# A change to a kernel

A Trainium2 kernel in Tile for eight cores. Each change is traced through the code before it is run; then its result is given, and at the end why.

## The inputs

From the reference program:

~~~python
kernel_name = 'mk_sandwich_d1_jaxref_r8_e9c993'
~~~

The reference program's inputs, by name, type and shape, before any split over the cores:

~~~text
L0_attn_x: bfloat16 [16, 512, 128]
L0_attn_wq_lat: bfloat16 [128, 32]
L0_attn_wk_lat: bfloat16 [128, 32]
L0_attn_wv_lat: bfloat16 [128, 32]
L0_attn_wq_heads: bfloat16 [32, 128]
L0_attn_wk_heads: bfloat16 [32, 128]
L0_attn_wv_heads: bfloat16 [32, 128]
L0_attn_w_proj: bfloat16 [128, 128]
L0_attn_b_proj: bfloat16 [128]
L0_ffn_Ws1: bfloat16 [128, 512]
L0_ffn_bs1: bfloat16 [512]
L0_ffn_Ws2: bfloat16 [256, 128]
L0_ffn_bs2: bfloat16 [128]
L0_ffn_We1: bfloat16 [12, 128, 768]
L0_ffn_be1: bfloat16 [12, 768]
L0_ffn_We2: bfloat16 [12, 384, 128]
L0_ffn_be2: bfloat16 [12, 128]
L0_ffn_Wr: bfloat16 [128, 12]
L0_ffn_br: bfloat16 [12]
~~~

## The kernel

This version passes the check below.

~~~python
import concourse.bass as bass
import concourse.tile as tile
from concourse import mybir
BF = mybir.dt.bfloat16
F16 = mybir.dt.float16
F32 = mybir.dt.float32
U32 = mybir.dt.uint32
I16 = mybir.dt.int16
ACTF = mybir.ActivationFunctionType
ALU = mybir.AluOpType
AX = mybir.AxisListType
RD = 4
NS = 1024
WIN = [min(512, NS // (r + 1)) for r in range(12)]
CAP = [320, 216, 170, 160, 148, 128, 112, 96, 88, 80, 72, 64]
ES = 768 + 384
ET = mybir.EngineType
def input_shard_spec():
    return {"L0_attn_x": (("core_a", "core_b", "hbm"), None, None)}
def kernel(tc, ins, outs):
    nc = tc.nc
    out = outs[0]
    V, G, S, T = nc.vector, nc.gpsimd, nc.scalar, nc.tensor
    SC = 1.0 / (8.0 ** 0.5)
    EPS = 1e-5
    with tc.sbuf_pool(name="const", bufs=1) as cp, tc.sbuf_pool(name="work", bufs=2) as wp, \
            tc.sbuf_pool(name="pp", bufs=5) as ppool, \
            tc.psum_pool(name="ps_m", bufs=2) as ps_m:
        cm_s, cm_y = tc.psum_pool(name="ps_s", bufs=2), tc.psum_pool(name="ps_y", bufs=1)
        ps_s, ps_y = cm_s.__enter__(), cm_y.__enter__()
        S.preload_act_table_set("natural_log_exp_and_others")
        x = cp.tile([128, 8, 128], BF, name="x")
        lat = cp.tile([128, 96], BF, name="lat")
        hd, hdv = cp.tile([64, 128], BF, name="hd"), cp.tile([32, 128], BF, name="hdv")
        hds = [hd, hd, hdv]
        xin = lambda b: ins["L0_attn_x"][b, :, :].rearrange("(h p t) c -> p h (t c)", h=2, t=2)
        xh = lambda b: x[:, 4 * b:4 * b + 4, :].rearrange("p (h t) c -> p h (t c)", h=2)
        nc.sync.dma_start(out=xh(0)[:, 0], in_=xin(0)[:, 0])
        ld = lambda e, i, n: (e.dma_start(out=lat[:, 32 * i:32 * i + 32], in_=ins[f"L0_attn_w{n}_lat"][:, :]),
                              e.dma_start(out=hd[32 * i:32 * i + 32, :] if i < 2 else hdv[:], in_=ins[f"L0_attn_w{n}_heads"][:, :]))
        ld(nc.scalar, 0, "q")
        ld(nc.sync, 1, "k")
        nc.sync.dma_start(out=xh(0)[:, 1], in_=xin(0)[:, 1])
        ld(nc.sync, 2, "v")
        nc.sync.dma_start(out=xh(1), in_=xin(1))
        wproj = cp.tile([128, 128], BF, name="wproj")
        nc.sync.dma_start(out=wproj[:], in_=ins["L0_attn_w_proj"][:, :])
        bproj = cp.tile([128, 128], BF, name="bproj")
        nc.sync.dma_start(out=bproj[:], in_=ins["L0_attn_b_proj"][:].rearrange("(o c) -> o c", o=1).broadcast_to([128, 128]))
        wraw = cp.tile([128, 524], BF, name="wraw")
        wall = cp.tile([128, 12, ES], BF, name="wall")
        wflat = wall[:].rearrange("p e h -> p (e h)")
        brow = cp.tile([128, 524], BF, name="brow")
        brs = [wp.tile([128, 8, 512], BF, name="Pw")[:].rearrange("p a b -> p (a b)")[:, 0:2304] for _ in range(2)]
        be = ins["L0_ffn_be1"][:, :].rearrange("(o e) h -> o e h", o=1)
        one = lambda a: a.rearrange("(o c) -> o c", o=1)
        nc.sync.dma_start(out=wraw[0:127, 0:512], in_=ins["L0_ffn_Ws1"][0:127, :])
        nc.sync.dma_start(out=wraw[0:127, 512:524], in_=ins["L0_ffn_Wr"][0:127, :])
        nc.sync.dma_start(out=wraw[127:128, 0:512], in_=one(ins["L0_ffn_bs1"][:]))
        nc.sync.dma_start(out=wraw[127:128, 512:524], in_=one(ins["L0_ffn_br"][:]))
        nc.sync.dma_start(out=wall[127:128, :, 0:768], in_=be)
        ws2 = cp.tile([128, 2, 128], BF, name="ws2")
        nc.sync.dma_start(out=ws2[:], in_=ins["L0_ffn_Ws2"][:, :].rearrange("(k p) d -> p k d", p=128))
        b2 = cp.tile([128, 128], BF, name="b2")
        gT = [cp.tile([128, 512], BF, name=f"gT{b}") for b in range(2)]
        for e in range(0, 12, 3):
            nc.sync.dma_start(out=wall[0:127, e:e + 3, 0:768],
                              in_=ins["L0_ffn_We1"][e:e + 3, 0:127, :].rearrange("e p h -> p e h"))
        for k in range(3):
            nc.sync.dma_start(out=wall[:, :, 768 + 128 * k:896 + 128 * k], in_=ins["L0_ffn_We2"][:, 128 * k:128 * k + 128, :].rearrange("e p d -> p e d"))
        identb = cp.tile([128, 128], BF, name="identb")
        ident = cp.tile([128, 128], F16, name="ident")
        ones = cp.tile([128, 128], BF, name="ones")
        tri = cp.tile([128, 128], BF, name="tri")
        mq = cp.tile([128, 8], F32, name="mq")
        epsc = cp.tile([128, 1], F32, name="epsc")
        nhalf = cp.tile([128, 8], F32, name="nhalf")
        onesj = cp.tile([128, 4, 32], BF, name="onesj")
        wpe = cp.tile([128, 128], BF, name="wpe")
        u32 = lambda ap: ap.bitcast(U32)
        vp, xg = [], []
        for b in range(2):
            vp.append(cp.tile([128, 4, 16, 32], BF, name=f"vp{b}"))
            xg.append(cp.tile([128, NS + 512], F16, name=f"xg{b}"))
        man = tc.manual_schedule(engines={ET.PE, ET.Activation, ET.DVE, ET.Pool})
        man.__enter__()
        V.memset(onesj[:], 0.0)
        V.memset(wpe[:], 0.0)
        G.memset(ones[:], 1.0)
        G.affine_select(out=identb[:], in_=ones[:], pattern=[[1, 128]], compare_op=ALU.is_equal, fill=0.0, base=0, channel_multiplier=-1)
        V.memset(epsc[:], EPS)
        V.memset(nhalf[:], -0.5)
        for j in range(4):
            V.memset(onesj[:, j, 8 * j:8 * j + 8], 1.0)
        V.memset(vp[0][:], 0.0)
        V.tensor_copy(out=ident[:], in_=identb[:])
        V.tensor_reduce(out=mq[:], in_=identb[:].rearrange("p (i j d) -> p j i d", i=2, j=8), axis=AX.XY, op=ALU.add)
        def warm(n):
            pm = ps_m.tile([128, 2, 128], F32, name="pm", tag="m")
            for _ in range(n):
                T.matmul(pm[:], lhsT=wpe[:], rhs=wpe[:].unsqueeze(1).broadcast_to([128, 2, 128]), start=True, stop=True)
        iota12 = cp.tile([128, 12], F32, name="iota12")
        iota_s = cp.tile([128, NS], F16, name="iota_s")
        info0 = cp.tile([128, 4], F32, name="info0")
        eoff = cp.tile([128, 12], F32, name="eoff")
        def late_consts():
            G.memset(u32(b2[:]), 0)
            nc.sync.dma_start(out=b2[0:12, :], in_=ins["L0_ffn_be2"][:, :])
            nc.sync.dma_start(out=b2[12:13, :], in_=one(ins["L0_ffn_bs2"][:]))
            G.memset(u32(brow[96:128, :]), 0)
            for t_ in brs:
                G.memset(u32(t_[96:128]), 0)
            G.memset(u32(vp[1][:].rearrange("p a b c -> p (a b c)")), 0)
            G.affine_select(out=tri[:], in_=ones[:], pattern=[[1, 128]], compare_op=ALU.is_gt, fill=0.0, base=0, channel_multiplier=-1)
            G.iota(iota12[:], pattern=[[1, 12]], base=0, channel_multiplier=0, allow_small_or_imprecise_dtypes=True)
            G.iota(iota_s[:], pattern=[[1, NS]], base=0, channel_multiplier=0, allow_small_or_imprecise_dtypes=True)
            G.iota(info0[:], pattern=[[128, 4]], base=0, channel_multiplier=1, allow_small_or_imprecise_dtypes=True)
            G.iota(eoff[:], pattern=[[ES, 12]], base=0, channel_multiplier=0, allow_small_or_imprecise_dtypes=True)
            for b in range(2):
                G.memset(u32(gT[b][:]), 0)
                G.memset(u32(xg[b][:, NS:]), 0)
            nc.sync.dma_start(out=brow[0:127, 0:512], in_=ins["L0_ffn_Ws1"][127:128, :].broadcast_to([127, 512]))
            nc.sync.dma_start(out=brow[0:127, 512:524], in_=ins["L0_ffn_Wr"][127:128, :].broadcast_to([127, 12]))
        ws1 = cp.tile([128, 524], F16, name="ws1")
        wall16 = wflat.bitcast(F16).rearrange("p (e h) -> p e h", e=12)
        def fold_weights():
            V.tensor_tensor(out=ws1[:], in0=wraw[:], in1=brow[:], op=ALU.subtract)
            for e in range(0, 12, 3):
                r3 = lambda a: a.rearrange("p (e h) -> p e h", e=3)
                br_ = brs[(e // 3) % 2]
                nc.sync.dma_start(out=r3(br_[0:127]), in_=ins["L0_ffn_We1"][e:e + 3, 127:128, :].rearrange("e p h -> p e h").broadcast_to([127, 3, 768]))
                yield
                V.tensor_tensor(out=wall16[:, e:e + 3, 0:768], in0=wall[:, e:e + 3, 0:768], in1=r3(br_), op=ALU.subtract)
        def drain(g):
            for _ in g:
                pass
        def ln_stats(src, n, tag, act=False):
            st = wp.tile([128, n, 6], F32, name="st", tag="st" + tag)
            mv = wp.tile([128, n, 2], F32, name="mv", tag="mv" + tag)
            rs = wp.tile([128, n], F32, name="rs", tag="rs" + tag)
            for t in range(n):
                V.bn_stats(out=st[:, t, :], in_=src(t))
            for t in range(n):
                V.bn_aggr(out=mv[:, t, :], in_=st[:, t, :])
            if act:
                S.activation(out=rs[:], in_=mv[:, :, 1], func=ACTF.Ln, bias=epsc[:])
                S.activation(out=rs[:], in_=rs[:], func=ACTF.Exp, scale=-0.5)
            else:
                V.tensor_scalar(out=rs[:], in0=mv[:, :, 1], scalar1=EPS, scalar2=None, op0=ALU.add)
                G.tensor_tensor(out=rs[:], in0=rs[:], in1=nhalf[:, 0:n], op=ALU.pow)
            return mv, rs
        def normalized(src, mv, rs, xn, t0, n):
            for t in range(n):
                V.tensor_scalar(out=xn[:, t0 + t, :], in0=src(t), scalar1=mv[:, t, 0:1], scalar2=rs[:, t:t + 1], op0=ALU.subtract, op1=ALU.mult)
        mine = cp.tile([128, 8, 128], BF, name="mine")
        x1 = cp.tile([128, 8, 128], F32, name="x1")
        wqkv = cp.tile([128, 384], F16, name="wqkv")
        def qkv_weights(i0, i1):
            rows = slice(32 * i0, 32 * i1)
            n = 32 * (i1 - i0)
            pt = ps_m.tile([96, 128], BF, name="pm", tag="m")
            T.transpose(pt[0:n], lat[:, rows], identb[:])
            latT = wp.tile([64, 128], BF, name="latT")
            warm(1)
            V.tensor_copy(out=latT[0:n], in_=pt[0:n])
            pw = ps_s.tile([128, 2, 512], F32, name="s_ps") if i0 == 0 else ps_m.tile([128, 1, 512], F32, name="pm", tag="m")
            for i in range(i1 - i0):
                T.matmul(pw[:, i, 0:128], lhsT=latT[32 * i:32 * i + 32, :], rhs=hds[i0 + i][32 * i:32 * i + 32, :], start=True, stop=True, tile_position=(32 * i, 0))
            S.copy(out=wqkv[:, 128 * i0:128 * i1].rearrange("p (a c) -> p a c", c=128), in_=pw[:, 0:i1 - i0, 0:128])
        def qkv(b, h, st):
            src = lambda t: x[:, 4 * b + 2 * h + t, :]
            first = b + h == 0
            mv, rs = ln_stats(src, 2, "a", act=(b == 0))
            yield
            xn = wp.tile([128, 2, 128], F16, name="xna")
            normalized(src, mv, rs, xn, 0, 2)
            yield
            pT = ps_m.tile([128, 2, 128], F16, name="pm", tag="m")
            for t in range(2):
                T.transpose(pT[:, t, :], xn[:, t, :], ident[:])
            xT = wp.tile([128, 256], F16, name="xTa")
            V.tensor_copy(out=xT[:].rearrange("c (p t) -> c p t", t=2), in_=pT[:].rearrange("c t p -> c p t"))
            yield
            if h == 0:
                st["qm"] = wp.tile([128, 8, 512], F16, name="qm")
                st["kT"] = wp.tile([128, 512], F16, name="kT")
            qs = slice(256 * h, 256 * h + 256)
            qm, kT = st["qm"], st["kT"]
            pq = ps_m.tile([128, 2, 256], F32, name="pm", tag="m")
            for i in range(2):
                T.matmul(pq[:, i, :], lhsT=wqkv[:, 128 * i:128 * i + 128], rhs=xT[:], start=True, stop=True)
            masks = (0, 1, 4, 5, 2, 3, 6, 7)
            if first:
                for j in masks[:2]:
                    S.activation(out=qm[:, j, qs], in_=pq[:, 0, :], func=ACTF.Copy, scale=mq[:, j:j + 1])
                masks = masks[2:]
            V.tensor_copy(out=kT[:, qs], in_=pq[:, 1, :])
            qT = wp.tile([128, 512], F16, name="qT", tag="qT")
            V.tensor_copy(out=qT[:, 0:256], in_=pq[:, 0, :])
            for j in masks:
                V.tensor_scalar(out=qm[:, j, qs], in0=qT[:, 0:256], scalar1=mq[:, j:j + 1], scalar2=None, op0=ALU.mult)
            yield
            pv = ps_m.tile([128, 2, 128], F32, name="pm", tag="m")
            for t in range(2):
                T.matmul(pv[:, t, :], lhsT=xT[:, 128 * t:128 * t + 128], rhs=wqkv[:, 256:384], start=True, stop=True)
            pv5 = pv[:].rearrange("p t (i j d) -> p t i j d", i=4, j=4)
            for j in range(4):
                V.tensor_copy(out=vp[b][:, 2 * h:2 * h + 2, j::4, 8 * j:8 * j + 8], in_=pv5[:, :, :, j, :])
        GROUPS = [[(j, 0, 256 * (j % 2), 0, 256) for j in jj] for jj in ((0, 1), (2, 3))]
        GROUPS += [[(j, 1, 128 * j, 128, 128) for j in range(4)]]
        GROUPS += [[(j, kb, 256 * kb, 256, 256) for kb in (0, 1)] for j in range(4)]
        GROUPS += [[(j, 2, 256 * (j % 2), 256, 256) for j in jj] for jj in ((0, 1), (2, 3))]
        GROUPS += [[(j, 3, 128 * j, 384, 128) for j in range(4)]]
        NG, NA = len(GROUPS), 3
        def s_mm(b, st, u):
            segs, sp = GROUPS[u // 2], u % 2
            s_ps = ps_s.tile([128, 2, 512], F32, name="s_ps")
            for (j, kb, co, q0, n) in segs:
                for s in range(2):
                    hs = slice(64 * s, 64 * s + 64)
                    T.matmul(s_ps[:, s, co:co + n], lhsT=st["kT"][hs, 128 * kb:128 * kb + 128],
                             rhs=st["qm"][hs, 4 * sp + j, q0:q0 + n], start=True, stop=True, tile_position=(64 * s, 0))
            st["s", u] = s_ps
        def softexp(b, st, u):
            segs = GROUPS[u // 2]
            P = ppool.tile([128, 2, 512], BF, name="P")
            S.activation(out=P[:], in_=st.pop(("s", u))[:], func=ACTF.Exp, scale=SC)
            kb = segs[0][1]
            v_ = None
            if kb in (1, 3) and len(segs) == 4:
                v_ = P[:].rearrange("p s (a q) -> p s a q", a=4)
                pat = [[0, 2], [0, 4], [1, 128]]
            elif segs[-1][1] == kb:
                v_ = P[:].rearrange("p s (a q) -> p s a q", a=2)[:, :, :, 0:128]
                pat = [[0, 2], [0, 2], [1, 128]]
            if v_ is not None:
                G.affine_select(out=v_, in_=v_, pattern=pat, compare_op=ALU.is_ge, fill=0.0, base=0, channel_multiplier=-1)
            st["p", u] = P
        def pv_mm(b, st, gi, den):
            h = int(gi >= NA)
            if gi in (0, NA) and not den:
                st["YD", h] = ps_y.tile([128, 2, 256], F32, name="YD", tag=f"YD{h}")
            dst = st["YD", h]
            first = bool(gi in (0, NA) and not den)
            last = bool(gi in (NA - 1, NG - 1) and den)
            Ps = [st["p", 2 * gi], st["p", 2 * gi + 1]]
            for si, (j, kb, co, q0, n) in enumerate(GROUPS[gi]):
                for i in range(4):
                    lh = onesj[:, j, :] if den else vp[b][:, kb, 4 * i + j, :]
                    T.matmul(dst[32 * i:32 * i + 32, den, q0 - 256 * h:q0 - 256 * h + n], lhsT=lh, rhs=Ps[i % 2][:, i // 2, co:co + n],
                             start=(first and si == 0), stop=(last and si == len(GROUPS[gi]) - 1), tile_position=(0, 32 * i), skip_group_check=True)
        def normalize(b, st, h):
            yd = st["YD", h]
            rec = wp.tile([128, 256], F32, name="rec")
            S.activation(out=rec[:], in_=yd[:, 1, :], func=ACTF.Ln)
            S.activation(out=rec[:], in_=rec[:], func=ACTF.Exp, scale=-1.0)
            yT = wp.tile([128, 256], BF, name="yT")
            V.tensor_tensor(out=yT[:], in0=yd[:, 0, :], in1=rec[:], op=ALU.mult)
            st["yT", h] = yT
        def post(b, st, h):
            yT = st["yT", h]
            pa = ps_m.tile([128, 2, 128], F32, name="pm", tag="m")
            T.matmul(pa[:], lhsT=identb[:], rhs=bproj[:].unsqueeze(1).broadcast_to([128, 2, 128]), start=True, stop=False, skip_group_check=True)
            for t in range(2):
                T.matmul(pa[:, t, :], lhsT=yT[:].rearrange("p (q t) -> p t q", t=2)[:, t, :], rhs=wproj[:], start=False, stop=(t == 1), skip_group_check=True)
            if h == 0:
                st["xn2"] = wp.tile([128, 4, 128], F16, name="xn2")
                st["xT2"] = wp.tile([128, 512], F16, name="xT2")
                st["mx"] = wp.tile([128, 4, 8], F32, name="mx")
                st["ix"] = wp.tile([128, 4, 8], U32, name="ix")
                st["sel2"] = wp.tile([128, 2, 4, 12], F32, name="sel2")
                st["sel"] = wp.tile([128, 4, 12], BF, name="sel")
            hs = slice(2 * h, 2 * h + 2)
            mv, rs = ln_stats(lambda t: pa[:, t, :], 2, "b")
            yield
            x1b = x1[:, 4 * b + 2 * h:4 * b + 2 * h + 2, :]
            for t in range(2):
                V.tensor_scalar(out=x1b[:, t, :], in0=pa[:, t, :], scalar1=mv[:, t, 0:1], scalar2=rs[:, t:t + 1], op0=ALU.subtract, op1=ALU.mult)
            V.tensor_tensor(out=x1b, in0=x1b, in1=x[:, 4 * b + 2 * h:4 * b + 2 * h + 2, :], op=ALU.add)
            mv, rs = ln_stats(lambda t: x1b[:, t, :], 2, "c")
            yield
            xn2, xT2 = st["xn2"], st["xT2"]
            normalized(lambda t: x1b[:, t, :], mv, rs, xn2, 2 * h, 2)
            V.memset(xn2[:, hs, 127:128], 1.0)
            yield
            pT = ps_m.tile([128, 2, 128], F16, name="pm", tag="m")
            for t in range(2):
                T.transpose(pT[:, t, :], xn2[:, 2 * h + t, :], ident[:])
            V.tensor_copy(out=xT2[:, 256 * h:256 * h + 256], in_=pT[:].rearrange("p t q -> p (t q)"))
            yield
            pl = ps_m.tile([128, 2, 12], F32, name="pm", tag="m")
            for t in range(2):
                c0 = 256 * h + 128 * t
                T.matmul(pl[:, t, :], lhsT=xT2[:, c0:c0 + 128], rhs=ws1[:, 512:524], start=True, stop=True)
            lg = wp.tile([128, 2, 12], F32, name="lg")
            V.tensor_copy(out=lg[:], in_=pl[:])
            mx, ix, sel2, sel = st["mx"], st["ix"], st["sel2"], st["sel"]
            for t in range(2):
                V.max(out=mx[:, 2 * h + t, :], in_=lg[:, t, :])
            for t in range(2):
                V.max_index(out=ix[:, 2 * h + t, :], in_max=mx[:, 2 * h + t, :], in_values=lg[:, t, :])
            ixf = wp.tile([128, 2, 2], F32, name="ixf")
            V.tensor_copy(out=ixf[:], in_=ix[:, hs, 0:2].rearrange("p t k -> p k t"))
            V.tensor_tensor(out=sel2[:, :, hs, :], in0=iota12[:].unsqueeze(1).unsqueeze(1).broadcast_to([128, 2, 2, 12]),
                            in1=ixf[:].unsqueeze(3).broadcast_to([128, 2, 2, 12]), op=ALU.is_equal)
            V.tensor_tensor(out=sel[:, hs, :], in0=sel2[:, 0, hs, :], in1=sel2[:, 1, hs, :], op=ALU.add)
        def route(b, st):
            mx, sel2, sel = st["mx"], st["sel2"], st["sel"]
            pc = ps_m.tile([128, 5, 12], F32, name="pm", tag="m")
            for t in range(4):
                T.matmul(pc[:, t + 1:5, :], lhsT=ones[:], rhs=sel[:, t, :].unsqueeze(1).broadcast_to([128, 4 - t, 12]), start=(t == 0), stop=False, skip_group_check=True)
            T.matmul(pc[:, 0:4, :], lhsT=tri[:], rhs=sel[:], start=False, stop=True, skip_group_check=True)
            cnt = wp.tile([128, 5, 12], F32, name="cnt")
            V.tensor_copy(out=cnt[:], in_=pc[:])
            key = wp.tile([128, 12], F32, name="key")
            V.scalar_tensor_tensor(out=key[:], in0=cnt[:, 4, :], scalar=16.0, in1=iota12[:], op0=ALU.mult, op1=ALU.subtract)
            q12 = [128, 12, 12]
            cm = wp.tile([128, 2, 12, 12], F32, name="cm")
            V.tensor_tensor(out=cm[:, 0], in0=key[:].unsqueeze(1).broadcast_to(q12), in1=key[:].unsqueeze(2).broadcast_to(q12), op=ALU.is_gt)
            V.tensor_tensor(out=cm[:, 1], in0=cm[:, 0], in1=cnt[:, 4, :].unsqueeze(1).broadcast_to(q12), op=ALU.mult)
            ro = wp.tile([128, 2, 12], F32, name="ro")
            V.tensor_reduce(out=ro[:], in_=cm[:], axis=AX.X, op=ALU.add)
            posE = wp.tile([128, 4, 12], F32, name="posE")
            V.tensor_tensor(out=posE[:], in0=cnt[:, 0:4, :], in1=ro[:, 1, :].unsqueeze(1).broadcast_to([128, 4, 12]), op=ALU.add)
            pp_ = wp.tile([128, 2, 4, 12], F32, name="pp_")
            V.tensor_tensor(out=pp_[:], in0=sel2[:], in1=posE[:].unsqueeze(1).broadcast_to([128, 2, 4, 12]), op=ALU.mult)
            pos = wp.tile([128, 2, 4], F32, name="pos")
            V.tensor_reduce(out=pos[:], in_=pp_[:], axis=AX.X, op=ALU.add)
            st["pos"] = pos
            yield
            vals = wp.tile([128, 2, 12], F32, name="vals")
            V.tensor_copy(out=vals[:, 0], in_=eoff[:])
            V.tensor_copy(out=vals[:, 1], in_=ro[:, 1])
            R = wp.tile([128, 12, 12], F32, name="R")
            V.tensor_tensor(out=R[:], in0=iota12[:].unsqueeze(2).broadcast_to(q12), in1=ro[:, 0, :].unsqueeze(1).broadcast_to(q12), op=ALU.is_equal)
            Rv = wp.tile([128, 2, 12, 12], F32, name="Rv", bufs=1)
            for k in range(2):
                V.tensor_tensor(out=Rv[:, k], in0=R[:], in1=vals[:, k, :].unsqueeze(1).broadcast_to(q12), op=ALU.mult)
            regs = wp.tile([128, 2, 12], F32, name="regs")
            V.tensor_reduce(out=regs[:], in_=Rv[:], axis=AX.X, op=ALU.add)
            ri = wp.tile([128, 2, 16], I16, name="ri")
            V.tensor_copy(out=ri[:, :, 0:12], in_=regs[:])
            st["ri"] = ri
            yield
            dlt = wp.tile([128, 4], F32, name="dlt")
            V.tensor_tensor(out=dlt[:], in0=mx[:, :, 1], in1=mx[:, :, 0], op=ALU.subtract)
            w2 = wp.tile([128, 2, 4], F32, name="w2")
            S.activation(out=dlt[:], in_=dlt[:], func=ACTF.Tanh, scale=0.5 / 1.5)
            G.tensor_scalar(out=w2[:, 0, :], in0=dlt[:], scalar1=-0.5, scalar2=0.5, op0=ALU.mult, op1=ALU.add)
            G.tensor_scalar(out=w2[:, 1, :], in0=dlt[:], scalar1=0.5, scalar2=0.5, op0=ALU.mult, op1=ALU.add)
            gt2 = wp.tile([128, 2, 4, 12], F32, name="gt2")
            G.tensor_tensor(out=gt2[:], in0=sel2[:], in1=w2[:].unsqueeze(3).broadcast_to([128, 2, 4, 12]), op=ALU.mult)
            gate = wp.tile([128, 4, 13], BF, name="gate")
            G.memset(gate[:, :, 12:13], 1.0)
            G.tensor_tensor(out=gate[:, :, 0:12], in0=gt2[:, 0], in1=gt2[:, 1], op=ALU.add)
            info = wp.tile([128, 4, 2, 2], F16, name="info")
            for k in range(2):
                G.tensor_copy(out=info[:, :, k, 0], in_=info0[:])
                G.tensor_copy(out=info[:, :, k, 1], in_=w2[:, k, :])
            st["info"], st["gate"] = info, gate
        def onehots(b, pos):
            P = wp.tile([128, 4, 2, NS], F16, name="Poh", bufs=1)
            for t in range(4):
                for k in range(2):
                    V.tensor_scalar(out=P[:, t, k, :], in0=iota_s[:], scalar1=pos[:, k, t:t + 1], scalar2=None, op0=ALU.is_equal)
            return P
        def dispatch(b, st):
            P, xn2 = st["P"], st["xn2"]
            for h in range(2):
                px = ps_m.tile([128, 512], F32, name="pm", tag="m")
                for t in range(4):
                    for k in range(2):
                        T.matmul(px[:], lhsT=xn2[:, t, :], rhs=P[:, t, k, 512 * h:512 * h + 512], start=(t + k == 0), stop=(t == 3 and k == 1))
                    yield
                (V.tensor_copy if h == 0 else S.copy)(out=xg[b][:, 512 * h:512 * h + 512], in_=px[:])
            info = st["info"]
            pi = ps_m.tile([128, 8, 2], F32, name="pm", tag="m")
            for blk in range(8):
                for t in range(4):
                    for k in range(2):
                        T.matmul(pi[:, blk, :], lhsT=P[:, t, k, 128 * blk:128 * blk + 128], rhs=info[:, t, k, :], start=(t + k == 0), stop=(t == 3 and k == 1))
            sinfo = wp.tile([128, 8, 2], F32, name="sinfo")
            V.tensor_copy(out=sinfo[:], in_=pi[:])
            st["si"] = sinfo
        def scatter(b, sinfo):
            Pw = wp.tile([128, 8, 512], BF, name="Pw")
            for blk in range(8):
                V.tensor_scalar(out=Pw[:, blk, :], in0=iota_s[:, 0:512], scalar1=sinfo[:, blk, 0:1], scalar2=sinfo[:, blk, 1:2], op0=ALU.is_equal, op1=ALU.mult)
            return Pw
        def geglu(dst, nch, W, wa, wg, rhs, via_act=False):
            per = max(1, min(nch, 512 // W))
            for c0 in range(0, nch, per):
                n = min(per, nch - c0)
                hg = ps_f.tile([128, 512], F32, name="h", tag="h", bufs=4)
                ha = ps_f.tile([128, 512], F32, name="h", tag="h", bufs=4)
                for w_, h_ in ((wg, hg), (wa, ha)):
                    for c in range(n):
                        T.matmul(h_[:, W * c:W * c + W], lhsT=w_(c0 + c), rhs=rhs, start=True, stop=True)
                gel = wp.tile([128, 512], BF, name="gel", bufs=3)
                S.activation(out=gel[:, 0:n * W], in_=hg[:, 0:n * W], func=ACTF.Gelu)
                if via_act:
                    hb = wp.tile([128, 512], BF, name="hb", tag="qT")
                    S.copy(out=hb[:, 0:n * W], in_=ha[:, 0:n * W])
                    ha = hb
                V.tensor_tensor(out=dst[:, c0:c0 + n, 0:W], in0=ha[:, 0:n * W].rearrange("p (c w) -> p c w", c=n),
                                in1=gel[:, 0:n * W].rearrange("p (c w) -> p c w", c=n), op=ALU.mult)
        def shared(b, xT2):
            acts = wp.tile([128, 2, 512], BF, name="acts")
            geglu(acts, 2, 512, lambda c: ws1[:, 128 * c:128 * c + 128], lambda c: ws1[:, 256 + 128 * c:384 + 128 * c], xT2[:], via_act=(b == 0))
            return acts
        def fetch(b, ri):
            ws = {}
            _, wd = nc.values_load_multi_w_load_instructions(ri[0:1, 0, RD:12], engines=[ET.SP], min_val=0, max_val=11 * ES, skip_runtime_bounds_check_because="argsort of 12 expert counts")
            for r in range(RD, 12):
                ws[r] = wp.tile([128, ES], BF, name=f"wsort{r}", bufs=1)
                nc.sync.dma_start(out=ws[r][:], in_=wflat[:, bass.ds(wd[r - RD], ES)])
            return ws
        def experts(b, st, wsort, acts):
            ri = st["ri"]
            yg = wp.tile([128, NS + 512], BF, name="yg")
            why = "argsort of 12 expert counts; starts are sums of counts"
            _, wo = nc.values_load_multi_w_load_instructions(ri[0:1, 0, 0:RD], engines=[ET.PE], min_val=0, max_val=11 * ES, skip_runtime_bounds_check_because=why)
            _, so = nc.values_load_multi_w_load_instructions(ri[0:1, 1, 0:12], engines=[ET.PE], min_val=0, max_val=NS, skip_runtime_bounds_check_because=why)
            _, sv = nc.values_load_multi_w_load_instructions(ri[0:1, 1, 0:12], engines=[ET.Activation], min_val=0, max_val=NS, skip_runtime_bounds_check_because=why)
            w16 = wflat.bitcast(F16)
            ups = {}
            def up(r):
                act = wp.tile([128, 3, 512], BF, name="act", bufs=3)
                if r < RD:
                    w1 = lambda c: w16[:, bass.ds(wo[r] + 128 * c, 128)]
                    w2_ = lambda c: wflat[:, bass.ds(wo[r] + 768 + 128 * c, 128)]
                else:
                    ws_ = wsort[r][:]
                    w1 = lambda c: ws_.bitcast(F16)[:, 128 * c:128 * c + 128]
                    w2_ = lambda c: ws_[:, 768 + 128 * c:896 + 128 * c]
                geglu(act, 3, CAP[r], w1, lambda c: w1(3 + c), xg[b][:, bass.ds(so[r], CAP[r])], via_act=(b == 0))
                ups[r] = act, w2_
            def down(r):
                act, w2_ = ups.pop(r)
                W = CAP[r]
                py = ps_f.tile([128, 512], F32, name="y", tag="y", bufs=2)
                for c in range(3):
                    T.matmul(py[:, 0:W], lhsT=w2_(c), rhs=act[:, c, 0:W], start=(c == 0), stop=(c == 2))
                S.copy(out=yg[:, bass.ds(sv[r], W)], in_=py[:, 0:W])
            cpool = (lambda shape, dt: ps_f.tile(shape, dt, name="y", tag="y", bufs=2)) if b == 0 else (lambda shape, dt: ps_m.tile(shape, dt, name="pm", tag="m"))
            gate = st["gate"]
            ys = wp.tile([128, 8, 128], BF, name="ys")
            Pw = scatter(b, st["si"])
            def opened():
                pg = cpool([13, 512], BF)
                for t in range(4):
                    T.transpose(pg[:, 128 * t:128 * t + 128], gate[:, t, :], identb[:])
                V.tensor_copy(out=gT[b][0:13, :], in_=pg[:])
                po = cpool([128, 4, 128], F32)
                for t in range(4):
                    ts = slice(128 * t, 128 * t + 128)
                    T.matmul(po[:, t, :], lhsT=gT[b][:, ts], rhs=b2[:], start=(t == 0), stop=False, skip_group_check=True)
                    for c in range(2):
                        T.matmul(po[:, t, :], lhsT=acts[:, c, ts], rhs=ws2[:, c, :], start=False, stop=False, skip_group_check=True)
                return po
            def slots(po, b0, b1):
                pt_ = cpool([128, 8, 128], BF)
                for blk in range(b0, b1):
                    T.transpose(pt_[:, blk, :], yg[:, 128 * blk:128 * blk + 128], identb[:])
                S.copy(out=ys[:, b0:b1, :], in_=pt_[:, b0:b1, :])
                for t in range(4):
                    for blk in range(b0, b1):
                        T.matmul(po[:, t, :], lhsT=Pw[:, blk, 128 * t:128 * t + 128], rhs=ys[:, blk, :], start=False, stop=(t == 3 and blk == 7), skip_group_check=True)
            po = opened() if b else None
            up(0)
            for r in range(12):
                if r < 11:
                    up(r + 1)
                down(r)
                if b and r == 8:
                    slots(po, 0, 6)
            if b:
                slots(po, 6, 8)
            else:
                po = opened()
                slots(po, 0, 8)
            mv, rs = ln_stats(lambda t: po[:, t, :], 4, "d")
            fin = wp.tile([128, 4, 128], F32, name="fin", bufs=1)
            if b == 0:
                nm = wp.tile([128, 4], F32, name="nm")
                G.tensor_tensor(out=nm[:], in0=mv[:, :, 0], in1=rs[:], op=ALU.mult)
                G.tensor_scalar(out=nm[:], in0=nm[:], scalar1=-1.0, scalar2=0.0, op0=ALU.mult, op1=ALU.add)
                for t in range(4):
                    S.activation(out=fin[:, t, :], in_=po[:, t, :], func=ACTF.Identity, scale=rs[:, t:t + 1], bias=nm[:, t:t + 1])
                G.tensor_tensor(out=mine[:, 0:4, :], in0=fin[:], in1=x1[:, 0:4, :], op=ALU.add)
            else:
                for t in range(4):
                    V.tensor_scalar(out=fin[:, t, :], in0=po[:, t, :], scalar1=mv[:, t, 0:1], scalar2=rs[:, t:t + 1], op0=ALU.subtract, op1=ALU.mult)
                V.tensor_tensor(out=mine[:, 4:8, :], in0=fin[:], in1=x1[:, 4:8, :], op=ALU.add)
        st0, st1 = {}, {}
        gens = {"A0": qkv(0, 0, st0), "B0": qkv(0, 1, st0), "A1": qkv(1, 0, st1), "B1": qkv(1, 1, st1),
                "pA0": post(0, st0, 0), "pB0": post(0, st0, 1), "pA1": post(1, st1, 0), "pB1": post(1, st1, 1),
                "r0": route(0, st0), "r1": route(1, st1), "f": fold_weights(), "d0": dispatch(0, st0)}
        go = lambda *names: [next(gens[n], None) for n in names]
        go("A0")
        warm(9)
        qkv_weights(0, 2)
        go("A0")
        warm(1)
        go("A0")
        warm(2)
        go("A0")
        warm(2)
        s_mm(0, st0, 0)
        s_mm(0, st0, 1)
        go("B0")
        qkv_weights(2, 3)
        go("A0", "B0", "B0")
        late_consts()
        def attn(b, st, s0, nxt=None):
            def ahead(u):
                if u < 2 * NG:
                    s_mm(b, st, u)
                elif nxt is not None:
                    s_mm(1 - b, nxt, u - 2 * NG)
            for u in range(2 * NG):
                hs = hooks.get(s0 + u, ())
                go(*[f for f in hs if isinstance(f, str)])
                softexp(b, st, u)
                for f in hs:
                    if not isinstance(f, str):
                        f()
                ahead(u + 2)
                if u >= 2:
                    pv_mm(b, st, u // 2 - 1, u % 2)
        def last0():
            for den in range(2):
                pv_mm(0, st0, NG - 1, den)
            normalize(0, st0, 1)
            warm(2)
        def hot0():
            st0["P"] = onehots(0, st0["pos"])
        hooks = {2: ["B0"], 4: ["B0"], 3: ["A1"], 5: ["A1"], 7: ["A1"], 8: [lambda: normalize(0, st0, 0), lambda: warm(2), "A1"], 9: ["A1"], 10: ["B1", "f", "f"], 11: ["pA0"], 12: ["B1"],
                 13: ["pA0", "f"], 14: ["B1"], 15: ["pA0", "B1"], 16: ["B1"], 17: ["pA0"], 18: ["f"], 19: ["pA0"], 20: ["f"],
                 21: [last0], 23: ["pB0"], 25: ["pB0"], 27: ["pB0"], 28: [lambda: normalize(1, st1, 0), lambda: warm(2)], 29: ["pB0"], 30: ["pA1"], 31: ["pB0"],
                 32: ["pA1"], 33: ["r0"], 34: ["pA1"], 36: [hot0], 38: ["d0"], 39: ["d0"]}
        attn(0, st0, 0, st1)
        attn(1, st1, 2 * NG)
        for den in range(2):
            pv_mm(1, st1, NG - 1, den)
        normalize(1, st1, 1)
        man.__exit__(None, None, None)
        cm_y.__exit__(None, None, None)
        cm_s.__exit__(None, None, None)
        ofl = out[:, :, :].rearrange("(r b) (h p t) c -> b h p r (t c)", b=2, h=2, t=2)
        with tc.psum_pool(name="ps_f", bufs=1, reuse_waits="tile") as ps_f:
            for n in ("r0", "d0", "f", "pA1", "pB1"):
                drain(gens[n])
            go("r1")
            st1["P"] = onehots(1, st1["pos"])
            drain(gens["r1"])
            drain(dispatch(1, st1))
            for b, st in ((0, st0), (1, st1)):
                acts = shared(b, st["xT2"])
                ws = fetch(b, st["ri"])
                experts(b, st, ws, acts)
        every = cp.tile([128, 2, 8, 512], BF, name="every")
        with tc.collective(replica_groups=[list(range(8))], shared_outs=[every[:]], sems=2) as cc:
            for b in range(2):
                cc.remote_dma_broadcast_einops(every[:, b], mine[:, 4 * b:4 * b + 4, :].rearrange("p a c -> p (a c)"), remote_sem=cc.sems[b], repeat="R p f -> S p R f")
            for b in range(2):
                cc.wait_inc(cc.sems[b], 16, acquire=[every[:, b]])
        for b in range(2):
            for h in range(2):
                (nc.sync if h == 0 else nc.scalar).dma_start(out=ofl[b, h], in_=every[:, b, :, 256 * h:256 * h + 256])
~~~

## The check

Each version is built for the chip and then run in the instruction-level simulator with its race detector on. The run must end, and the outputs must be finite and agree with the reference within bounds. A version can fail by a data race, a semaphore race, a deadlock, NaN or inf, wrong values, a read of memory that it has not written, or a refusal by the build. The simulator fills memory that was never written with NaN and refuses most reads of bytes that still belong to an earlier tile. Tile gives a tile its slot at its first write; tiles of one tag take their slots in the order in which the code first writes them, while other ready work may be reordered; a deadlock over slots is found when the kernel is built. The race detector takes semaphore waits and drains, with what follows from them, as order. Queue order serves between TensorE's matmuls and transposes, except in the row-tile case below; on another engine it does not order a compute instruction's write after an earlier compute instruction's read, whatever the distance. It also counts as data races, when nothing orders them, two engines on one PSUM bank and 32-partition quadrant, reads included; two matmuls from different row tiles of one tiling mode into one bank and quadrant; and two Pool instructions in which different Q7 cores both read or both write the same 16 partitions, the cores being counted from each operand's start partition. A wait on an engine's compute instruction covers its earlier compute instructions. Most reads of SBUF or PSUM bytes last written under another tensor's name are refused, padding included.

## Change 1, to the kernel above

~~~diff
--- before.py
+++ after.py
@@ -43,10 +43,10 @@
         nc.sync.dma_start(out=xh(0)[:, 1], in_=xin(0)[:, 1])
         ld(nc.sync, 2, "v")
         nc.sync.dma_start(out=xh(1), in_=xin(1))
-        wproj = cp.tile([128, 128], BF, name="wproj")
-        nc.sync.dma_start(out=wproj[:], in_=ins["L0_attn_w_proj"][:, :])
-        bproj = cp.tile([128, 128], BF, name="bproj")
-        nc.sync.dma_start(out=bproj[:], in_=ins["L0_attn_b_proj"][:].rearrange("(o c) -> o c", o=1).broadcast_to([128, 128]))
+        wraw2 = cp.tile([128, 128], BF, name="wraw2")
+        nc.sync.dma_start(out=wraw2[:], in_=ins["L0_attn_w_proj"][:, :])
+        braw = cp.tile([128, 128], BF, name="braw")
+        nc.sync.dma_start(out=braw[:], in_=ins["L0_attn_b_proj"][:].rearrange("(o c) -> o c", o=1).broadcast_to([128, 128]))
         wraw = cp.tile([128, 524], BF, name="wraw")
         wall = cp.tile([128, 12, ES], BF, name="wall")
         wflat = wall[:].rearrange("p e h -> p (e h)")
@@ -80,9 +80,9 @@
         u32 = lambda ap: ap.bitcast(U32)
         vp, xg = [], []
         for b in range(2):
-            vp.append(cp.tile([128, 4, 16, 32], BF, name=f"vp{b}"))
+            vp.append(cp.tile([128, 4, 4, 160], BF, name=f"vp{b}"))
             xg.append(cp.tile([128, NS + 512], F16, name=f"xg{b}"))
-        man = tc.manual_schedule(engines={ET.PE, ET.Activation, ET.DVE, ET.Pool})
+        man = tc.manual_schedule(engines={ET.PE, ET.Activation, ET.DVE})
         man.__enter__()
         V.memset(onesj[:], 0.0)
         V.memset(wpe[:], 0.0)
@@ -129,8 +129,14 @@
                 r3 = lambda a: a.rearrange("p (e h) -> p e h", e=3)
                 br_ = brs[(e // 3) % 2]
                 nc.sync.dma_start(out=r3(br_[0:127]), in_=ins["L0_ffn_We1"][e:e + 3, 127:128, :].rearrange("e p h -> p e h").broadcast_to([127, 3, 768]))
-                yield
-                V.tensor_tensor(out=wall16[:, e:e + 3, 0:768], in0=wall[:, e:e + 3, 0:768], in1=r3(br_), op=ALU.subtract)
+                if e == 0:
+                    for f in range(3):
+                        for c in range(0, 768, 256):
+                            G.tensor_tensor(out=wall16[:, f, c:c + 256], in0=wall[:, f, c:c + 256], in1=br_[:, 768 * f + c:768 * f + c + 256], op=ALU.subtract)
+                else:
+                    yield
+                    V.tensor_tensor(out=wall16[:, e:e + 3, 0:768], in0=wall[:, e:e + 3, 0:768], in1=r3(br_), op=ALU.subtract)
+            yield
         def drain(g):
             for _ in g:
                 pass
@@ -161,16 +167,15 @@
             pt = ps_m.tile([96, 128], BF, name="pm", tag="m")
             T.transpose(pt[0:n], lat[:, rows], identb[:])
             latT = wp.tile([64, 128], BF, name="latT")
-            warm(1)
             V.tensor_copy(out=latT[0:n], in_=pt[0:n])
             pw = ps_s.tile([128, 2, 512], F32, name="s_ps") if i0 == 0 else ps_m.tile([128, 1, 512], F32, name="pm", tag="m")
             for i in range(i1 - i0):
                 T.matmul(pw[:, i, 0:128], lhsT=latT[32 * i:32 * i + 32, :], rhs=hds[i0 + i][32 * i:32 * i + 32, :], start=True, stop=True, tile_position=(32 * i, 0))
-            S.copy(out=wqkv[:, 128 * i0:128 * i1].rearrange("p (a c) -> p a c", c=128), in_=pw[:, 0:i1 - i0, 0:128])
+            (S.copy if i0 == 0 else V.tensor_copy)(out=wqkv[:, 128 * i0:128 * i1].rearrange("p (a c) -> p a c", c=128), in_=pw[:, 0:i1 - i0, 0:128])
         def qkv(b, h, st):
             src = lambda t: x[:, 4 * b + 2 * h + t, :]
             first = b + h == 0
-            mv, rs = ln_stats(src, 2, "a", act=(b == 0))
+            mv, rs = ln_stats(src, 2, "a", act=first)
             yield
             xn = wp.tile([128, 2, 128], F16, name="xna")
             normalized(src, mv, rs, xn, 0, 2)
@@ -203,9 +208,8 @@
             pv = ps_m.tile([128, 2, 128], F32, name="pm", tag="m")
             for t in range(2):
                 T.matmul(pv[:, t, :], lhsT=xT[:, 128 * t:128 * t + 128], rhs=wqkv[:, 256:384], start=True, stop=True)
-            pv5 = pv[:].rearrange("p t (i j d) -> p t i j d", i=4, j=4)
-            for j in range(4):
-                V.tensor_copy(out=vp[b][:, 2 * h:2 * h + 2, j::4, 8 * j:8 * j + 8], in_=pv5[:, :, :, j, :])
+            V.tensor_copy(out=vp[b][:, 2 * h:2 * h + 2, :, :].rearrange("p t i (j e) -> p (t i) j e", e=40)[:, :, :, 0:8],
+                          in_=pv[:].rearrange("p t (i j d) -> p (t i) j d", i=4, j=4))
         GROUPS = [[(j, 0, 256 * (j % 2), 0, 256) for j in jj] for jj in ((0, 1), (2, 3))]
         GROUPS += [[(j, 1, 128 * j, 128, 128) for j in range(4)]]
         GROUPS += [[(j, kb, 256 * kb, 256, 256) for kb in (0, 1)] for j in range(4)]
@@ -246,7 +250,7 @@
             Ps = [st["p", 2 * gi], st["p", 2 * gi + 1]]
             for si, (j, kb, co, q0, n) in enumerate(GROUPS[gi]):
                 for i in range(4):
-                    lh = onesj[:, j, :] if den else vp[b][:, kb, 4 * i + j, :]
+                    lh = onesj[:, j, :] if den else vp[b][:, kb, i, 32 * j:32 * j + 32]
                     T.matmul(dst[32 * i:32 * i + 32, den, q0 - 256 * h:q0 - 256 * h + n], lhsT=lh, rhs=Ps[i % 2][:, i // 2, co:co + n],
                              start=(first and si == 0), stop=(last and si == len(GROUPS[gi]) - 1), tile_position=(0, 32 * i), skip_group_check=True)
         def normalize(b, st, h):
@@ -254,13 +258,20 @@
             rec = wp.tile([128, 256], F32, name="rec")
             S.activation(out=rec[:], in_=yd[:, 1, :], func=ACTF.Ln)
             S.activation(out=rec[:], in_=rec[:], func=ACTF.Exp, scale=-1.0)
-            yT = wp.tile([128, 256], BF, name="yT")
+            yT = wp.tile([128, 256], F16, name="yT")
             V.tensor_tensor(out=yT[:], in0=yd[:, 0, :], in1=rec[:], op=ALU.mult)
             st["yT", h] = yT
+        wproj, bproj = cp.tile([128, 128], F16, name="wproj"), cp.tile([128, 128], F16, name="bproj")
+        def center_proj():
+            for raw, dst in ((wraw2, wproj), (braw, bproj)):
+                m = wp.tile([128, 1], F32, name="cmean", bufs=2)
+                V.tensor_reduce(out=m[:], in_=raw[:], axis=AX.X, op=ALU.add)
+                V.tensor_scalar(out=m[:], in0=m[:], scalar1=1.0 / 128, scalar2=None, op0=ALU.mult)
+                V.tensor_scalar(out=dst[:], in0=raw[:], scalar1=m[:], scalar2=None, op0=ALU.subtract)
         def post(b, st, h):
             yT = st["yT", h]
             pa = ps_m.tile([128, 2, 128], F32, name="pm", tag="m")
-            T.matmul(pa[:], lhsT=identb[:], rhs=bproj[:].unsqueeze(1).broadcast_to([128, 2, 128]), start=True, stop=False, skip_group_check=True)
+            T.matmul(pa[:], lhsT=ident[:], rhs=bproj[:].unsqueeze(1).broadcast_to([128, 2, 128]), start=True, stop=False, skip_group_check=True)
             for t in range(2):
                 T.matmul(pa[:, t, :], lhsT=yT[:].rearrange("p (q t) -> p t q", t=2)[:, t, :], rhs=wproj[:], start=False, stop=(t == 1), skip_group_check=True)
             if h == 0:
@@ -275,8 +286,7 @@
             yield
             x1b = x1[:, 4 * b + 2 * h:4 * b + 2 * h + 2, :]
             for t in range(2):
-                V.tensor_scalar(out=x1b[:, t, :], in0=pa[:, t, :], scalar1=mv[:, t, 0:1], scalar2=rs[:, t:t + 1], op0=ALU.subtract, op1=ALU.mult)
-            V.tensor_tensor(out=x1b, in0=x1b, in1=x[:, 4 * b + 2 * h:4 * b + 2 * h + 2, :], op=ALU.add)
+                V.scalar_tensor_tensor(out=x1b[:, t, :], in0=pa[:, t, :], scalar=rs[:, t:t + 1], in1=x[:, 4 * b + 2 * h + t, :], op0=ALU.mult, op1=ALU.add)
             mv, rs = ln_stats(lambda t: x1b[:, t, :], 2, "c")
             yield
             xn2, xT2 = st["xn2"], st["xT2"]
@@ -498,20 +508,11 @@
                 "r0": route(0, st0), "r1": route(1, st1), "f": fold_weights(), "d0": dispatch(0, st0)}
         go = lambda *names: [next(gens[n], None) for n in names]
         go("A0")
-        warm(9)
+        warm(11)
         qkv_weights(0, 2)
-        go("A0")
-        warm(1)
-        go("A0")
-        warm(2)
-        go("A0")
-        warm(2)
+        go("A0", "A0", "B0", "A0")
         s_mm(0, st0, 0)
         s_mm(0, st0, 1)
-        go("B0")
-        qkv_weights(2, 3)
-        go("A0", "B0", "B0")
-        late_consts()
         def attn(b, st, s0, nxt=None):
             def ahead(u):
                 if u < 2 * NG:
@@ -535,9 +536,10 @@
             warm(2)
         def hot0():
             st0["P"] = onehots(0, st0["pos"])
-        hooks = {2: ["B0"], 4: ["B0"], 3: ["A1"], 5: ["A1"], 7: ["A1"], 8: [lambda: normalize(0, st0, 0), lambda: warm(2), "A1"], 9: ["A1"], 10: ["B1", "f", "f"], 11: ["pA0"], 12: ["B1"],
-                 13: ["pA0", "f"], 14: ["B1"], 15: ["pA0", "B1"], 16: ["B1"], 17: ["pA0"], 18: ["f"], 19: ["pA0"], 20: ["f"],
-                 21: [last0], 23: ["pB0"], 25: ["pB0"], 27: ["pB0"], 28: [lambda: normalize(1, st1, 0), lambda: warm(2)], 29: ["pB0"], 30: ["pA1"], 31: ["pB0"],
+        hooks = {0: [lambda: qkv_weights(2, 3), lambda: go("A0", "B0", "B0"), late_consts], 2: ["B0"], 4: ["B0"], 3: ["A1"], 5: ["A1"], 7: ["A1"],
+                 8: [lambda: normalize(0, st0, 0), lambda: warm(2)], 9: ["A1", center_proj], 10: ["A1"], 11: ["pA0"], 12: ["B1"], 13: ["pA0"], 14: ["B1"], 15: ["pA0"], 16: ["B1"],
+                 17: ["B1", "B1"], 18: ["pA0"], 19: ["pA0"], 20: ["f", "f"],
+                 21: [last0], 23: ["pB0"], 24: ["f"], 25: ["pB0"], 27: ["pB0"], 28: [lambda: normalize(1, st1, 0), lambda: warm(2)], 29: ["pB0"], 30: ["pA1"], 31: ["pB0"],
                  32: ["pA1"], 33: ["r0"], 34: ["pA1"], 36: [hot0], 38: ["d0"], 39: ["d0"]}
         attn(0, st0, 0, st1)
         attn(1, st1, 2 * NG)
~~~

### Trace

1. Hunks in order.
- Loads: `wproj`/`bproj` become raw BF tiles `wraw2`/`braw`.
- `vp` goes from [128,4,16,32] to [128,4,4,160].
- Pool leaves `manual_schedule`.
- `fold_weights`: the e=0 fold moves to nine Pool `tensor_tensor` pieces, there is no yield for e=0, and a trailing yield is added.
- `qkv_weights`: a `warm(1)` goes, and the (2,3) evacuation is on VectorE.
- `qkv`: `act=first`.
- V scatter into `vp`: one strided copy. `pv_mm` takes `vp[b][:, kb, i, 32*j:32*j+32]`.
- `yT` is F16. New F16 `wproj`/`bproj` are written by `center_proj`, with tag `cmean`.
- `post`: `ident` replaces `identb`, and one fused `scalar_tensor_tensor` builds `x1b`.
- Prologue: `qkv_weights(2,3)`, `A0/B0/B0` and `late_consts` move into hook 0.
- `hooks`: `A1`, `B1`, `pA0` and `f` are retimed.

2. `vp` layout. Does the 32-wide window contain only head j? The copy writes 8 columns at 40j' inside each 160. The window is 32j to 32j+31. Head j sits at 40j−32j = 8j, as `onesj` has it. For j=3, head 2 occupies 80..87 and the window starts at 96. For j=0, head 1 starts at 40 and the window ends at 31. Each window holds one head and zeros. The remaining columns are zeroed by `V.memset(vp[0][:], 0.0)` and by the Pool memset of `vp[1]` in `late_consts`, traced before the first V write of each. The copy's shape is [128, 8, 4, 8] on both sides. This is consistent.

3. `center_proj`. Are the F16 `wproj`/`bproj` written before `post` reads them? Hook 9 lists `["A1", center_proj]`, and the first `pA0` is at hook 11, which runs after it. Subtracting each row's mean over output columns, in the weight and in the bias, makes the mean of `pa` zero up to rounding, so multiplying by `rs` alone replaces `(pa - mean) * rs`. `ident` and `bproj` are both F16; `yT` and `wproj` are both F16. The fused op has one PSUM input (`pa`) and one SBUF tensor (`x`), within the one-PSUM-input limit that the Trainium skill's PSUM page gives for VectorE. This closes.

4. Prologue order. Calls of A0: one before `warm(11)`, then `go("A0", "A0", "B0", "A0")`, so four calls reach the yield after the `qm` writes. `s_mm` 0 and 1 read `kT` and `qm` for h=0, all written. A0's fifth call needs `wqkv[:, 256:384]`, and hook 0 runs `qkv_weights(2, 3)` first. `pv_mm` starts at u=2, after that. B0: call 1 in the prologue, 2 and 3 in hook 0, 4 at hook 2, 5 at hook 4. The first read of the second half of `qm` is unit 6, issued by `ahead(6)` at u=4, after hook 2. This is in order.

5. Second batch. A1 is called at 3, 5, 7, 9 and 10, which is five calls. B1 is called at 12, 14, 16, 17 and 17, also five. NG is 2+1+4+2+1 = 10, so attention 0 has 20 units, and `s_mm(1, ...)` starts at u=18 with both complete.

6. Pool fold. Does the in-place `wall16[:, f, c:c+256]` stay within its own bytes? Both dtypes are 2 bytes and the ranges coincide. All operands are SBUF and start at partition 0, so each Q7 core keeps its own 16 partitions. `br_` is 2304 wide, and 768·2+512+256 = 2304. Row 127 is zero from the memset in `late_consts`, traced at hook 0, before any `f`. No fault here.

7. When does `fold_weights` first run, and who reads `ws1` before that? The generator's first line is `V.tensor_tensor(out=ws1[:], in0=wraw[:], in1=brow[:], op=ALU.subtract)`. It is the only write of `ws1`. Before the change, hook 10 had `["B1", "f", "f"]`. Now `f` appears at `20: ["f", "f"]` and `24: ["f"]`, and the rest is drained after the loops. Nothing in the prologue or in `late_consts` advances it. So the first write of `ws1` is traced at u=20.

8. Readers of `ws1`. In `post` the yields are: after stats "b" (1), after stats "c" (2), after `V.memset(xn2[:, hs, 127:128], 1.0)` (3), after the `xT2` copy (4). The fifth call executes `T.matmul(pl[:, t, :], lhsT=xT2[:, c0:c0 + 128], rhs=ws1[:, 512:524], start=True, stop=True)`. The `pA0` hooks are now 11 (call 1), 13 (2), 15 (3), 18 (4) and 19 (5). `attn(0, ...)` uses s0=0, so u=19 runs `go("pA0")` and traces this matmul before u=20 traces the fold.

9. Could scheduling repair that? Tile records dependences in the order the code writes: a read traced before the write makes the write wait for the read, not the reverse. PE and DVE are also under `manual_schedule`. `ws1` is a `bufs=1` const tile with no other writer, no memset and no DMA, so the matmul for t=0 at u=19 reads columns 512:524 of a tile never written. This is certain on every schedule, and the values would feed the router logits.

10. Remaining places. `pB0`'s fifth call is at 31, after `f` at 20. `shared` comes later still. The fold of experts 3 to 11 ends in the drain of "f", before the expert loop. Space: `vp` grows 1 KiB per copy and the two projection tiles 512 bytes together, which is small growth. The (2,3) evacuation on VectorE reads a PSUM tile into SBUF F16, which is legal.

11. Weighing: every other changed place closes. The retimed `f` hook leaves `ws1` unwritten when `pA0`'s fifth stage reads it. The forecast is a refusal for reading never-written memory. Printed lines do not show whether the builder or the simulator would speak first; the nature of the fault is the same. NaN further on would only be its consequence.

Verdict before the run: it reads memory that it has not written, or goes out of bounds (chance of passing: 3 in 100).

### Result

The version read memory that it had not written, or went out of bounds.

~~~text
concourse.bass_interp.WorkerFailure: Worker process crashed during simulation: 1 (exit code 1), 2 (exit code 1), 3 (exit code 1), 4 (exit code 1), 5 (exit code 1), 6 (exit code 1), 7 (exit code 1), 8 (exit code 1)
Worker 1 raised RuntimeError: Attempt to read data for sbuf tensor ws1_184 (id: 38) accessed memory that's uninitialized
(The other workers' errors are in this exception's `raised`, and on stderr.)
~~~

## Trying a fix

Steps 7 to 9 found this fault. The message's sbuf tensor `ws1_184` (id: 38) is `ws1`, read by the fifth `pA0` call at hook 19 before `f` first writes it at hook 20. The identical program gives all 8 workers the same crash; worker 1's error is printed.

~~~diff
--- before.py
+++ after.py
@@ -539,5 +539,5 @@
         hooks = {0: [lambda: qkv_weights(2, 3), lambda: go("A0", "B0", "B0"), late_consts], 2: ["B0"], 4: ["B0"], 3: ["A1"], 5: ["A1"], 7: ["A1"],
                  8: [lambda: normalize(0, st0, 0), lambda: warm(2)], 9: ["A1", center_proj], 10: ["A1"], 11: ["pA0"], 12: ["B1"], 13: ["pA0"], 14: ["B1"], 15: ["pA0"], 16: ["B1"],
-                 17: ["B1", "B1"], 18: ["pA0"], 19: ["pA0"], 20: ["f", "f"],
+                 17: ["B1", "B1"], 18: ["pA0", "f"], 19: ["pA0"], 20: ["f"],
                  21: [last0], 23: ["pB0"], 24: ["f"], 25: ["pB0"], 27: ["pB0"], 28: [lambda: normalize(1, st1, 0), lambda: warm(2)], 29: ["pB0"], 30: ["pA1"], 31: ["pB0"],
                  32: ["pA1"], 33: ["r0"], 34: ["pA1"], 36: [hot0], 38: ["d0"], 39: ["d0"]}
~~~

The first `f` step now writes all of `ws1` at hook 18, after `late_consts` filled `brow` and before the router matmul at hook 19. The counts of `f` calls and the tile sizes stay equal, and no PSUM tile moves. The nine Pool pieces come two hooks earlier, among the mask selections. What remains is a race or wrong values that the crash hid; the other paths recount cleanly. Chance of passing: 82 in 100.

The patched version passed the check.

The run confirms that `18: ["pA0", "f"]` closes the fault, though not on a chip, where the patched version was not run. It cures it: the write now precedes the read in the code. Only the retiming of one `f` step is given up; by the order of the calls `19: ["f", "pA0"]` would also put the write first, but it was not run. "Gives all 8 workers the same crash" guesses at left-out lines: all 8 show exit code 1, but only worker 1's error text is printed.

## Why change 1 failed

The deciding rule comes from the code's order: Tile tracks dependences as instructions are traced, so an earlier read can only make the later write wait, never the reverse. Before the change, `10: ["B1", "f", "f"]` stood nine units ahead of the fifth `pA0` and protected the read.

A chip would be harmed: the code's order makes the router multiply by whatever SBUF held, giving wrong logits (not run).

The trace in hindsight. Steps 7 to 9 decided it, and they hold. The result settles the doubt left in step 11: the build went through and the simulator refused the read. The patched version differs only in the hooks, so the `vp` layout and `center_proj`, closed in steps 2 and 3, stand in it unchanged, and so do the lines of the Pool fold of step 6, which is now traced two units earlier.

To carry over. When a change retimes the stages of generators in a hook table, count for each stage which call writes a const tile and which call of another generator first reads it, and compare their unit numbers and, within one unit, their order in the hook.
